# A change to a kernel

A Trainium2 kernel in raw Bass. Each change is traced through the code before it is run; then its result is given, and at the end why.

## The inputs

The reference program's inputs, by name, type and shape:

~~~text
L0_attn_x: float32 [8, 512, 128]
L0_attn_time_decay: float32 [128]
L0_attn_time_first: float32 [128]
L0_attn_W_tm: float32 [128, 384]
L0_attn_g1: float32 [128]
L0_attn_b1: float32 [128]
L0_attn_tmk: float32 [1, 1, 128]
L0_attn_tmv: float32 [1, 1, 128]
L0_attn_tmr: float32 [1, 1, 128]
L0_attn_W_cm: float32 [128, 512]
L0_attn_W_cp: float32 [512, 128]
L0_attn_g2: float32 [128]
L0_attn_b2: float32 [128]
L0_attn_cmk: float32 [1, 1, 128]
L0_attn_cmr: float32 [1, 1, 128]
L0_ffn_Wr: float32 [128, 8]
L0_ffn_br: float32 [8]
L0_ffn_W_up: float32 [4, 128, 341]
L0_ffn_b_up: float32 [4, 341]
L0_ffn_W_down: float32 [8, 341, 128]
L0_ffn_b_down: float32 [8, 128]
~~~

## The kernel

This version passes the check below. Parts that the changes do not touch are left out, as marked.

~~~python
from contextlib import ExitStack
import concourse.bass as bass
from concourse import mybir
ALU = mybir.AluOpType
ACT = mybir.ActivationFunctionType
F32 = mybir.dt.float32
F16 = mybir.dt.float16
BF16 = mybir.dt.bfloat16
I32 = mybir.dt.int32
U32 = mybir.dt.uint32
AX = mybir.AxisListType
PARAMS = ["time_decay", "time_first", "g1", "b1", "tmk", "tmv", "tmr", "g2", "b2", "cmk", "cmr"]
MIXES = ["tmk", "tmv", "tmr", "cmk"]
def rwkv_plus_expert_choice(nc, x, chan_cols, chan_rows, W_tm, W_cm, W_cp, Wr, br, W_up, b_up_t, W_down, b_down, out):
    B, T, C = x.shape
    E = Wr.shape[1]
    NGRP, _, F = W_up.shape
    EG = E // NGRP
    P = 128
    assert C == P and T == 4 * P and E == B and EG == 2
    Q = T // P
    NTOK = B * T
    NF = B * Q
    KTOP = NTOK // E
    NG = KTOP // P
    FJ = [min(P, F - P * j) for j in range((F + P - 1) // P)]
    NJ = W_cm.shape[1] // C
    TP = T + 2
    ROW = C + E
    PAIRS = B // 2
    LN_EPS, WKV_EPS, NEG_INF = 1e-5, 1e-8, -1e38
    LO, HI = 32, KTOP // 32
    TINY, SCALE = 2.0 ** -126, 2.0 ** 100
    EXP_STEPS = (64, 32, 16, 8, 4, 2, 1)
    MAN_BITS = 23
    TURN_STEPS = 7
    assert len(EXP_STEPS) == 7 and 1 + TURN_STEPS * (PAIRS - 1) + 1 == MAN_BITS
    CH = P // E
    W = NTOK // CH
    xn_rows = nc.dram_tensor("xn_rows", [NTOK, ROW], F32, kind="Internal").ap()
    y_base = nc.dram_tensor("y_base", [NTOK, C], F32, kind="Internal").ap()
    x_v = x.rearrange("b (q p) c -> b p q c", q=Q)
    out_v = out.rearrange("b (q p) c -> b p q c", q=Q)
    base_v = y_base.rearrange("(b q p) c -> b p q c", p=P, q=Q)
    rows_v = xn_rows.rearrange("(f p) c -> p f c", p=P)
    ctx = ExitStack()
    with ctx:
        def sb(name, shape, dt=F32):
            return ctx.enter_context(nc.sbuf_tensor(name, shape, dt))
        def pb(name, shape, dt=F32):
            return ctx.enter_context(nc.psum_tensor(name, shape, dt))
        def sem(name):
            return ctx.enter_context(nc.semaphore(name))
        xtok = sb("xtok", [P, B, T])
        htok = sb("htok", [P, B, T])
        xT = sb("xT", [P, B, TP])
        kd = sb("kd", [P, B, T])
        st = sb("st", [P, B, TP])
        vb = sb("vb", [P, B, T])
        rb = sb("rb", [P, B, T])
        ca = sb("ca", [P, B, T])
        cb = sb("cb", [P, B, T])
# ... lines 63 to 66 left out
        col = {n: par[:, i:i + 1] for i, n in enumerate(PARAMS)}
# ... lines 68 to 127 left out
        moe = [pb("moe0", [P, T]), pb("moe1", [P, T])]
# ... lines 129 to 171 left out
        lns_ready = sem("lns_ready")
        e_ready = sem("e_ready")
# ... lines 174 to 202 left out
        yo_added = sem("yo_added")
# ... lines 204 to 206 left out
        z_ready = sem("z_ready")
        rr_ready = sem("rr_ready")
        kk_psum = sem("kk_psum")
        kk_ready = sem("kk_ready")
        sq_ready = sem("sq_ready")
        dve_sq_ready = sem("dve_sq_ready")
        vv_psum = sem("vv_psum")
        x2_ready = sem("x2_ready")
        x2tok_psum = sem("x2tok_psum")
        base_loaded = [sem("base_loaded0"), sem("base_loaded1")]
        res_ready = sem("res_ready")
        out_stored = sem("out_stored")
        loads = [(par[:, :], chan_cols), (wtm[:, :], W_tm),
                 (mixrow[:, :, :], chan_rows.rearrange("(o n) c -> o n c", o=1).broadcast_to([P, len(MIXES), C])),
                 (wr[:, :], Wr), (brc[:, :], br.rearrange("(e o) -> e o", o=1)),
                 (wcm[:, :], W_cm)]
        late = [(wcp[:, :, :], W_cp.rearrange("(j k) c -> k j c", j=NJ)),
                (wup[:, :, :], W_up.rearrange("g h f -> h g f"))]
        for j, fj in enumerate(FJ):
            late.append((bup[0:fj, :, j], b_up_t[P * j:P * j + fj, :]))
            late.append((wdn[0:fj, :, j, :], W_down[:, P * j:P * j + fj, :].rearrange("e f c -> f e c")))
        late.append((wdn[FJ[-1]:FJ[-1] + 1, :, len(FJ) - 1, :], b_down.rearrange("(o e) c -> o e c", o=1)))
        N_LOADS, N_LATE = 16 * len(loads), 16 * len(late)
        parts = [(0, 1), (2, 3, 4), (5, 6, 7)]
        rs_part = {b: n + 1 for n, mine in enumerate(parts) for b in mine}
        ORDER = [("ln", 0), ("ln", 1), ("ln", 2), ("ln", 3), ("eexp", 0), ("eexp", 1), ("eexp", 2), ("fetch", 0),
                 ("eexp", 3), ("widen", 0), ("fetch", 1), ("gates", 0), ("narrow", 0), ("widen", 1),
                 ("gates", 1), ("fetch", 2), ("narrow", 1), ("gates", 2), ("widen", 2), ("gates", 3),
                 ("fetch", 3), ("narrow", 2), ("x1tok", 0), ("widen", 3), ("fetch", 4), ("narrow", 3),
                 ("x1tok", 1), ("widen", 4), ("xn2T", 0), ("rr", 0), ("fetch", 5), ("narrow", 4), ("up", 0),
                 ("squares", 0), ("x1tok", 2), ("widen", 5), ("xn2T", 1), ("rr", 1), ("fetch", 6), ("narrow", 5),
                 ("up", 1), ("squares", 1), ("x1tok", 3), ("down", 0), ("widen", 6), ("fetch", 7), ("narrow", 6),
                 ("up", 2), ("squares", 2), ("down", 1), ("xn2T", 2), ("rr", 2), ("widen", 7), ("up", 3),
                 ("squares", 3), ("down", 2), ("narrow", 7), ("up", 4), ("squares", 4), ("down", 3), ("xn2T", 3),
                 ("rr", 3), ("up", 5), ("squares", 5), ("down", 4), ("up", 6), ("squares", 6), ("down", 5),
                 ("x2tok", 0), ("x2tok", 1), ("up", 7), ("squares", 7), ("x2tok", 2), ("down", 6), ("x2tok", 3),
                 ("x2tok", 4), ("x2tok", 5), ("down", 7), ("x2tok", 6), ("x2tok", 7)]
        SPLIT_FROM = 5
        tp_turn = {}
        for kind, n in ORDER:
            for b in (2 * n, 2 * n + 1) if kind in ("x1tok", "xn2T") else (n,) if kind == "fetch" else ():
                tp_turn[kind, b] = len(tp_turn)
        act_squares = [(b, j) for b in range(B) for j in range(NJ) if b < SPLIT_FROM or j % 2 == 0]
        dve_squares = [(b, j) for b in range(B) for j in range(NJ) if (b, j) not in act_squares]
        def position(b):
            return (0 if b < 2 else len(EXP_STEPS) + 1 + TURN_STEPS * (b // 2 - 1)) + 3 * (b % 2)
        def rsqrt(engine, link, k, part):
            y, t, u = rs[:, 0:k, part], nt[:, 0:k, part], va[:, 0:k, part]
            link(engine.tensor_scalar(y.bitcast(I32), u.bitcast(I32), -0.5, float(0x5F3759DF), ALU.mult, ALU.add))
            for _ in range(3):
                link(engine.tensor_tensor(t, y, y, ALU.mult))
                link(engine.tensor_tensor(t, t, u, ALU.mult))
                link(engine.tensor_scalar(t, t, -0.5, 1.5, ALU.mult, ALU.add))
                link(engine.tensor_tensor(y, y, t, ALU.mult))
        block = ctx.enter_context(nc.Block())
        @block.sync
        def _(sp):
            def tiles(t, b):
                return t[:, b, :].rearrange("p (q c) -> p q c", q=Q)
            for b in range(B):
                sp.dma_start(tiles(xtok, b), x_v[b, :, :, :]).then_inc(x_loaded[b], 16)
            with nc.allow_non_contiguous_dma(reason="a few hundred bias values"):
                for dst, src in late:
                    sp.dma_start(dst, src).then_inc(late_loaded, 16)
            sp.dma_start(y_base.rearrange("(a n) c -> a (n c)", a=16),
                         x.rearrange("b (h t) c -> (b h) (t c)", h=2)).then_inc(base_copied, 16)
            with sp.Fori(0, PAIRS) as i:
                sp.wait_ge(xn_ready, i * 2 + 2)
                sp.dma_start(rows_v[:, bass.ts(i, 2 * Q), 0:C],
                             htok[:, bass.ts(i, 2), :].rearrange("p b (q c) -> p (b q) c", q=Q)).then_inc(rows_stored, 16)
            sp.wait_ge(prob_ready, 1)
            sp.dma_start(rows_v[:, :, C:ROW], prob[:, :, :]).then_inc(probs_stored, 16)
            sp.wait_ge(yo_added, E)
            for s in range(2):
                sp.dma_start(tiles(xtok, s), base_v[s, :, :, :]).then_inc(base_loaded[s], 16)
            with sp.Fori(1, PAIRS) as i:
                for s in range(2):
                    sp.wait_ge(base_loaded[s], i * 16)
                    sp.dma_start(tiles(xtok, i * 2 + s), base_v[i * 2 + s, :, :, :]).then_inc(base_loaded[s], 16)
            with sp.Fori(0, B) as b:
                sp.wait_ge(res_ready, b + 1)
                sp.dma_start(out_v[b, :, :, :], tiles(xtok, b)).then_inc(out_stored, 16)
            sp.wait_ge(out_stored, 16 * B)
            sp.wait_ge(rows_stored, 16 * PAIRS)
            sp.wait_ge(probs_stored, 16)
        @block.gpsimd
        def _(pool):
            n = [0]
            def link(ins):
                n[0] += 1
                ins.then_inc(pool_step, 1)
                pool.wait_ge(pool_step, n[0])
            g = nc.gpsimd
            g.memset(st[:, :, 0:1], NEG_INF)
# ... lines 301 to 316 left out
            for k, mine in enumerate(parts):
                pool.wait_ge(mv_ready, k + 1)
                part = slice(mine[0] * Q, (mine[-1] + 1) * Q)
                g.tensor_scalar(va[:, 0, part], mv[:, part, 1], 1.0, LN_EPS, ALU.mult, ALU.add)
# ... lines 321 to 323 left out
                g.tensor_scalar(nb[:, part], nb[:, part], -1.0, 0.0, ALU.mult, ALU.add).then_inc(rs_ready, 1)
            pool.wait_ge(w_loaded, N_LOADS)
            g.tensor_scalar(om[:, :], par[:, :], -1.0, 1.0, ALU.mult, ALU.add)
            g.tensor_scalar(negw[:, :], col["time_decay"], -1.0, 0.0, ALU.mult, ALU.add)
            g.tensor_scalar(wrow[:, :], wrow[:, :], col["time_decay"], None, ALU.mult)
# ... lines 329 to 331 left out
            pool.sem_inc(weights_ready, 1)
            pool.wait_ge(xp_ready, 1)
            pool.wait_ge(rows_stored, 16 * PAIRS)
            for b in range(B):
                link(g.tensor_scalar(htok[:, b, :], xT[:, b, 0:T], omc["tmr"], None, ALU.mult))
                pool.wait_ge(r_copied, b + 1)
                g.tensor_tensor(rb[:, b, :], rb[:, b, :], htok[:, b, :], ALU.add).then_inc(r_ready, 1)
            pool.wait_ge(probs_stored, 16)
            pool.wait_ge(base_copied, 16)
            pool.wait_ge(idx_ready, 1)
            def gather(e):
                for k in range(NG):
                    g.indirect_dma_start(out=gath[:, e, k, :], out_offset=None, in_=xn_rows[:, :],
                                         in_offset=bass.IndirectOffsetOnAxis(ap=idx[:, e * NG + k:e * NG + k + 1], axis=0),
                                         ).then_inc(gathered[e], 16)
            def scatter(e):
                s = e % 2
                pool.wait_ge(yo_ready, e + 1)
                for k in range(NG):
                    g.indirect_dma_start(out=y_base[:, :],
                                         out_offset=bass.IndirectOffsetOnAxis(ap=idx[:, e * NG + k:e * NG + k + 1], axis=0),
                                         in_=yo[:, s, k, :], in_offset=None, compute_op=ALU.add).then_inc(scattered[s], 16)
            def landed(e):
                pool.wait_ge(scattered[e % 2], 16 * NG * (e // 2 + 1))
                pool.sem_inc(yo_added, 1)
            ahead = 4
            gather(0)
            gather(1)
            pool.wait_ge(idx_ready, 2)
            link(g.memset(mid[:, :, len(FJ) - 1, :], 1.0))
            pool.sem_inc(mid_ones, 1)
            for e in range(2, ahead):
                gather(e)
            for e in range(E):
                if e:
                    landed(e - 1)
                scatter(e)
                if e + ahead < E:
                    gather(e + ahead)
            landed(E - 1)
        @block.scalar
        def _(act):
            a = nc.scalar
            for dst, src in loads:
                act.dma_start(dst, src).then_inc(w_loaded, 16)
            a.preload_act_table_set("natural_log_exp_and_others")
            for b in range(B + 1):
                if b < B:
                    act.wait_ge(xT_psum, b + 1)
                    a.copy(xT[:, b, 1:T + 1], tp[b % 2][:, :]).then_inc(xT_ready, 1)
                if b == 0:
                    act.wait_ge(w_loaded, N_LOADS)
                else:
                    act.wait_ge(lgT_psum, b)
                    a.activation(rb[0:E, b - 1, :], mm[(b - 1) % 2][0:E, :], ACT.Identity, bias=brc[:, 0:1]).then_inc(lgT_ready, 1)
            def h_token_major(b):
                act.wait_ge(rs_ready, rs_part[b])
                act.wait_ge(x_loaded[b], 16)
                for q in range(Q):
                    f = b * Q + q
                    last = a.activation(vb[:, b, P * q:P * q + P], xtok[:, b, P * q:P * q + P], ACT.Identity,
                                        bias=nb[:, f:f + 1], scale=rs[:, 1, f:f + 1])
                last.then_inc(h_ready, 1)
            h_token_major(0)
            act.wait_ge(lmax_ready, 1)
            a.activation(prob[:, :, :], prob[:, :, :], ACT.Exp).then_inc(lexp_ready, 1)
            def h_channel_major(b):
                act.wait_ge(hT_psum, b + 1)
                a.activation(ca[:, b, :], tp[b == 1][:, :], ACT.Identity, bias=col["b1"], scale=col["g1"]).then_inc(hT_ready, 1)
            def copy_r(b):
                act.wait_ge(r_psum, b + 1)
                a.copy(rb[:, b, :], kvr_ps[b % 2][2][:, :]).then_inc(r_copied, 1)
            def abexp(i):
                act.wait_ge(ab_ready, i + 1)
                act.wait_ge(r_psum, 2 * i + 2)
                a.activation(ca[:, 2 * i:2 * i + 2, :], kd[:, 2 * i:2 * i + 2, :], ACT.Relu, bias=negw[:, 0:1])
                a.activation(cb[:, 2 * i:2 * i + 2, :], kd[:, 2 * i:2 * i + 2, :], ACT.Relu, bias=col["time_decay"],
                             scale=-1.0).then_inc(relu_ready, 1)
                act.wait_ge(relu_ready, i + 1)
                a.activation(ca[:, 2 * i:2 * i + 2, :], ca[:, 2 * i:2 * i + 2, :], ACT.Exp, scale=-1.0)
                a.activation(cb[:, 2 * i:2 * i + 2, :], cb[:, 2 * i:2 * i + 2, :], ACT.Exp, scale=-1.0).then_inc(abexp_ready, 1)
            h_channel_major(0)
            h_token_major(1)
# ... lines 415 to 422 left out
            def ln(i):
                act.wait_ge(s_ready, 2 * i + 2)
                a.activation(st[:, 2 * i:2 * i + 2, 0:T], st[:, 2 * i:2 * i + 2, 0:T], ACT.Ln,
                             bias=weps[:, 0:1]).then_inc(lns_ready, 1)
            def eexp(i):
                act.wait_ge(e_ready, i + 1)
                a.activation(ca[:, 2 * i:2 * i + 2, :], ca[:, 2 * i:2 * i + 2, :], ACT.Exp, scale=-1.0)
                a.activation(cb[:, 2 * i:2 * i + 2, :], cb[:, 2 * i:2 * i + 2, :], ACT.Exp).then_inc(eexp_ready, 1)
            def gates(i):
                act.wait_ge(e_ready, i + 1)
                if i == 0:
                    act.wait_ge(r_ready, B)
                a.activation(kd[:, 2 * i:2 * i + 2, :], kd[:, 2 * i:2 * i + 2, :], ACT.Sigmoid, bias=col["time_first"])
                a.activation(rb[:, 2 * i:2 * i + 2, :], rb[:, 2 * i:2 * i + 2, :], ACT.Sigmoid).then_inc(gates_ready, 1)
            def fetch(e):
                n = tp_turn["fetch", e]
                act.wait_ge(tp_filled, n + 1)
                if e == 0:
                    act.wait_ge(idx_psum, 2)
                a.copy(xg[:, e % 2, :], tp[n % 2][:, :]).then_inc(tp_copied, 1)
            def widen(e):
                if e == 0:
                    act.wait_ge(mid_ones, 1)
                    act.wait_ge(late_loaded, N_LATE)
                for j, fj in enumerate(FJ):
                    act.wait_ge(up_psum, e * len(FJ) + (j + 1))
                    a.activation(mid[0:fj, e % 2, j, :], moe[j % 2][0:fj, :], ACT.Silu,
                                 bias=bup[0:fj, e // EG, j:j + 1]).then_inc(mid_ready, 1)
            def narrow(e):
                act.wait_ge(down_psum, e + 1)
                if e >= 2:
                    act.wait_ge(yo_added, e - 1)
                for k in range(NG):
                    last = a.activation(yo[:, e % 2, k, :], moe[1][:, C * k:C * k + C], ACT.Copy,
                                        scale=gath[:, e, k, C + e:C + e + 1])
                last.then_inc(yo_ready, 1)
            def x1tok(i):
                for b in (2 * i, 2 * i + 1):
                    n = tp_turn["x1tok", b]
                    act.wait_ge(tp_filled, n + 1)
                    a.copy(ca[:, b, :], tp[n % 2][:, :]).then_inc(tp_copied, 1)
            def xn2T(i):
                for b in (2 * i, 2 * i + 1):
                    n = tp_turn["xn2T", b]
                    act.wait_ge(tp_filled, n + 1)
                    a.activation(rb[:, b, :], tp[n % 2][:, :], ACT.Identity, bias=col["b2"], scale=col["g2"])\
                        .then_inc(tp_copied, 1)
            def rr(i):
                act.wait_ge(z_ready, i + 1)
                a.activation(cb[:, 2 * i:2 * i + 2, :], cb[:, 2 * i:2 * i + 2, :], ACT.Sigmoid).then_inc(rr_ready, 1)
            def squares(b):
                for j in range(NJ):
                    if (b, j) not in act_squares:
                        continue
                    n, z = act_squares.index((b, j)), rel[:, b % 2, j, :]
                    act.wait_ge(kk_ready, b * NJ + (j + 1))
                    a.activation(z, z, ACT.Relu).then_inc(act_step, 1)
                    act.wait_ge(act_step, n + 1)
                    a.activation(z, z, ACT.Square).then_inc(sq_ready, 1)
            for kind, n in ORDER:
                {"ln": ln, "eexp": eexp, "gates": gates, "fetch": fetch, "widen": widen, "narrow": narrow, "x1tok": x1tok, "xn2T": xn2T, "rr": rr,
                 "squares": squares}.get(kind, lambda n: None)(n)
        @block.vector
        def _(dve):
            v = nc.vector
            steps = [0]
            per = [0, 0]
            def link(ins):
                per[0] += 1
                ins.then_inc(dve_step, 1)
                dve.wait_ge(dve_step, per[1] + (steps[0] + per[0]))
            def turn(i, size):
                steps[0] += per[0] if not isinstance(per[1], int) or per[1] == 0 else 0
                per[0], per[1] = 0, i * size
            def turned(size, turns):
                assert per[0] == size, (per[0], size)
                steps[0] += size * turns
                per[0], per[1] = 0, 0
            def statistics(t, b):
                for q in range(Q):
                    last = v.bn_stats(stats[:, b * Q + q, :], t[:, b, P * q:P * q + P])
                return last
            def aggregate(b):
                for q in range(Q):
                    last = v.bn_aggr(mv[:, b * Q + q, :], stats[:, b * Q + q, :])
                return last
            def normalise(dst, src, b, k):
                for q in range(Q):
                    f = b * Q + q
                    last = v.tensor_scalar(dst[:, b, P * q:P * q + P], src[:, b, P * q:P * q + P], mv[:, f, 0:1],
                                           rs[:, k, f:f + 1], ALU.subtract, ALU.mult)
                return last
            for n in range(len(parts) + 1):
# ... lines 516 to 522 left out
                    last.then_inc(mv_ready, 1)
                if n >= 1:
                    dve.wait_ge(rs_ready, n)
                    for b in parts[n - 1]:
                        normalise(htok, xtok, b, 0).then_inc(xn_ready, 1)
            def mix(dst, b, name, psum, psum_sem, ready, first=0):
                dve.wait_ge(psum_sem, b + (1 + first))
                v.scalar_tensor_tensor(dst[:, b, :], xT[:, b, 0:T], omc[name], psum[:, :],
                                       ALU.mult, ALU.add).then_inc(ready, 1)
            def coefficients(i):
                d = kd[:, bass.ts(i, 2), :]
                v.tensor_scalar(ca[:, bass.ts(i, 2), :], d, col["time_decay"], 0.0, ALU.subtract, ALU.max)
                v.tensor_scalar(cb[:, bass.ts(i, 2), :], d, col["time_decay"], 0.0, ALU.subtract, ALU.min)\
                    .then_inc(e_ready, 1)
            dve.wait_ge(logits_psum, B)
            link(v.tensor_reduce(rmax[:, :], lg, AX.X, ALU.max))
            v.tensor_tensor(prob[:, :, :], lg, rmax[:, :].unsqueeze(2).broadcast_to([P, NF, E]), ALU.subtract)\
                .then_inc(lmax_ready, 1)
            dve.wait_ge(xT_ready, B)
            v.tensor_copy(xT[:, :, 0:1], xT[:, :, 1:2]).then_inc(xp_ready, 1)
            dve.wait_ge(lexp_ready, 1)
            link(v.tensor_reduce(rmax[:, :], prob[:, :, :], AX.X, ALU.add))
            link(v.reciprocal(rmax[:, :], rmax[:, :]))
# ... lines 546 to 551 left out
            def reach():
                with nc.allow_low_precision(reason="counts up to 256 are exact in bfloat16"):
                    v.tensor_scalar(hit[:, :], pE[:, :], cand[:, 0:1], 0.0, ALU.is_ge, ALU.add, accum_out=cnt[:, 0:1])\
                        .then_inc(cnt_ready, 1)
            def exponent_step(n):
                dve.wait_ge(count_psum, n + 1)
                h = EXP_STEPS[n] / 2
                if h >= 1:
                    link(v.tensor_scalar(ok[:, :], cps, KTOP - 0.5, 2.0 ** h - 2.0 ** -h, ALU.is_ge, ALU.mult))
                    link(v.scalar_tensor_tensor(cand[:, :], ok[:, :], 2.0 ** -h, cand[:, :], ALU.add, ALU.mult))
                    reach()
            def mantissa_step(n):
                dve.wait_ge(count_psum, n + len(EXP_STEPS) + 1)
                link(v.tensor_scalar(ok[:, :], cps, KTOP - 0.5, 0.5, ALU.is_ge, ALU.subtract))
                link(v.scalar_tensor_tensor(cand[:, :], ok[:, :], delta[:, 0:1], cand[:, :], ALU.mult, ALU.add))
                reach()
                v.tensor_scalar(delta[:, :], delta[:, :], 0.5, None, ALU.mult)
            def running_max(b):
                dve.wait_ge(k_ready, b + 1)
                v.tensor_tensor_scan(st[:, b, 1:T + 1], wrow[:, :], kd[:, b, :], NEG_INF,
                                     ALU.add, ALU.max).then_inc(m_ready, 1)
            def below_max(i):
                dve.wait_ge(m_ready, i * 2 + 2)
                v.tensor_tensor(kd[:, bass.ts(i, 2), :], kd[:, bass.ts(i, 2), :], st[:, bass.ts(i, 2), 0:T], ALU.subtract)\
                    .then_inc(ab_ready, 1)
            def mix_k(b, s):
                mix(kd, b, "tmk", kvr_ps[s][0], k_psum, k_ready)
            def mix_v(b, s):
                mix(vb, b, "tmv", kvr_ps[s][1], v_psum, v_ready)
# ... lines 581 to 618 left out
            def exp_sum(b):
                dve.wait_ge(abexp_ready, b // 2 + 1)
                v.tensor_tensor_scan(st[:, b, 1:T + 1], ca[:, b, :], cb[:, b, :], 1.0, ALU.mult, ALU.add)\
                    .then_inc(s_ready, 1)
# ... lines 623 to 646 left out
            link(v.tensor_copy(lo16[:, :], slot_lo[:, :]))
            dve.wait_ge(rows_stored, 16 * PAIRS)
            dve.wait_ge(h_ready, B)
            dve.wait_ge(r_ready, B)
            def experts_half(t, g):
                return t.rearrange("p (l n) -> p l n", l=2)[:, :, P // 2 * g:P // 2 * (g + 1)]
            def one_hot_hi(g):
                for h in range(HI):
                    last = v.tensor_scalar(experts_half(oh_hi[:, h, :], g), experts_half(hi16[:, :], g), float(h), None,
                                           ALU.is_equal)
                link(last)
                oh = oh_hi.rearrange("p h (l n) -> p h l n", l=2)
                for l in range(2):
                    half = slice(P // 2 * g, P // 2 * (g + 1))
                    v.tensor_tensor(oh[:, :, l, half], oh[:, :, l, half],
                                    centred[:, P * l:P * l + P][:, half].unsqueeze(1).broadcast_to([P, HI, P // 2]), ALU.mult)
            def one_hot_lo(g):
                for l in range(LO):
                    last = v.tensor_scalar(experts_half(oh_lo[:, l, :], g), experts_half(lo16[:, :], g), float(l), None,
                                           ALU.is_equal)
                last.then_inc(onehot_ready, 1)
            def indices(g):
                dve.wait_ge(idx_psum, g + 1)
                f_v = idxf[:, :].rearrange("l (e h) -> l e h", e=E)[:, E // 2 * g:E // 2 * (g + 1), :]
                link(v.tensor_scalar(f_v, idx_ps[:, E // 2 * g:E // 2 * (g + 1), :], float(NTOK // 2), None, ALU.add))
                f_g = idxf[:, :].rearrange("l (n j) -> l n j", j=P // LO)
                half = slice(E * NG // 2 * g, E * NG // 2 * (g + 1))
                for j in range(P // LO):
                    last = v.tensor_copy(idx[LO * j:LO * j + LO, half], f_g[:, half, j])
                last.then_inc(idx_ready, 1)
            one_hot_hi(0)
            one_hot_lo(0)
            one_hot_hi(1)
            exp_sum(2)
            indices(0)
            one_hot_lo(1)
            for b in range(3, B):
                exp_sum(b)
            def above_state(i):
                dve.wait_ge(lns_ready, i + 1)
                link(v.tensor_tensor(kd[:, bass.ts(i, 2), :], kd[:, bass.ts(i, 2), :], st[:, bass.ts(i, 2), 0:T], ALU.subtract))
                coefficients(i)
            above_state(0)
            indices(1)
            with dve.Fori(1, PAIRS) as i:
                turn(i - 1, 1)
                above_state(i)
            turned(1, PAIRS - 1)
            dve.wait_ge(lns_ready, PAIRS)
            link(v.memset(st[:, :, 0:1], 0.0))
            with dve.Fori(0, PAIRS) as i:
                turn(i, 1)
                dve.wait_ge(eexp_ready, i + 1)
                link(v.tensor_tensor(cb[:, bass.ts(i, 2), :], cb[:, bass.ts(i, 2), :], vb[:, bass.ts(i, 2), :], ALU.mult))
                for s in range(2):
                    b = i * 2 + s
                    v.tensor_tensor_scan(st[:, b, 1:T + 1], ca[:, b, :], cb[:, b, :], 0.0, ALU.mult, ALU.add)\
                        .then_inc(aa_ready, 1)
            turned(1, PAIRS)
            def attended(i):
                pr = slice(2 * i, 2 * i + 2)
                dve.wait_ge(gates_ready, i + 1)
                dve.wait_ge(aa_ready, i * 2 + 2)
                y, aa, x1 = ca[:, pr, :], st[:, pr, 0:T], xT[:, pr, 1:T + 1]
                link(v.tensor_tensor(y, vb[:, pr, :], aa, ALU.subtract))
                link(v.tensor_tensor(y, y, kd[:, pr, :], ALU.mult))
                link(v.tensor_tensor(y, y, aa, ALU.add))
                link(v.tensor_tensor(y, y, rb[:, pr, :], ALU.mult))
                link(v.tensor_tensor(x1, y, x1, ALU.add))
                v.tensor_copy(xT[:, pr, 0:1], xT[:, pr, T:T + 1]).then_inc(x1_ready, 1)
            def normalise_x1(i):
                mine = (2 * i, 2 * i + 1)
                for b in mine:
                    dve.wait_ge(tp_copied, tp_turn["x1tok", b] + 1)
                    last = statistics(ca, b)
                link(last)
# ... lines 723 to 728 left out
                for b in mine:
                    normalise(ca, ca, b, 0).then_inc(xn2_ready, 1)
            def mix_terms(i):
                pr = slice(2 * i, 2 * i + 2)
                xp = xT[:, pr, 0:T]
                v.tensor_scalar(kd[:, pr, :], xp, omc["cmk"], None, ALU.mult)
                link(v.tensor_scalar(cb[:, pr, :], xp, omc["cmr"], None, ALU.mult))
            def receptance(i):
                pr = slice(2 * i, 2 * i + 2)
                dve.wait_ge(tp_copied, tp_turn["xn2T", 2 * i + 1] + 1)
                v.scalar_tensor_tensor(cb[:, pr, :], rb[:, pr, :], col["cmr"], cb[:, pr, :], ALU.mult, ALU.add)\
                    .then_inc(z_ready, 1)
            def square(b, j):
                z = rel[:, b % 2, j, :]
                dve.wait_ge(kk_ready, NJ * b + j + 1)
                v.scalar_tensor_tensor(z, z, 0.0, z, ALU.max, ALU.mult).then_inc(dve_sq_ready, 1)
            def hidden(b):
                if b >= 2:
                    dve.wait_ge(vv_psum, b - 1)
                for j in range(NJ):
                    n = NJ * b + j
                    dve.wait_ge(kk_psum, n + 1)
                    v.tensor_tensor(rel[:, b % 2, j, :], kk_ps[n % 3][:, :], kd[:, b, :], ALU.add).then_inc(kk_ready, 1)
                    if (b, j - 1) in dve_squares:
                        square(b, j - 1)
                if (b, NJ - 1) in dve_squares:
                    square(b, NJ - 1)
            def x2(b):
                dve.wait_ge(vv_psum, b + 1)
                dve.wait_ge(rr_ready, b // 2 + 1)
                link(v.tensor_tensor(st[:, b, 0:T], mv_ps[:, :], cb[:, b, :], ALU.mult))
                v.tensor_tensor(st[:, b, 0:T], st[:, b, 0:T], xT[:, b, 1:T + 1], ALU.add).then_inc(x2_ready, 1)
            def result(b):
                dve.wait_ge(x2tok_psum, b + 1)
                dve.wait_ge(base_loaded[b % 2], 16 * (b // 2 + 1))
                v.tensor_tensor(xtok[:, b, :], xtok[:, b, :], moe[b % 2][:, :], ALU.add).then_inc(res_ready, 1)
            for stage, n in [(attended, 0), (attended, 1), (mix_terms, 0), (normalise_x1, 0), (attended, 2),
                             (receptance, 0), (mix_terms, 1), (normalise_x1, 1), (hidden, 0), (attended, 3),
                             (receptance, 1), (hidden, 1), (mix_terms, 2), (normalise_x1, 2), (x2, 0), (hidden, 2),
                             (receptance, 2), (x2, 1), (hidden, 3), (mix_terms, 3), (normalise_x1, 3), (x2, 2),
                             (hidden, 4), (receptance, 3), (x2, 3), (hidden, 5), (x2, 4), (hidden, 6), (x2, 5),
                             (result, 0), (hidden, 7), (result, 1), (result, 2), (x2, 6), (result, 3), (result, 4),
                             (result, 5), (x2, 7), (result, 6), (result, 7)]:
                stage(n)
        @block.tensor
        def _(pe):
            t = nc.tensor
            def wait(s, value):
                if value > 0:
                    pe.wait_ge(s, value)
            pe.wait_ge(consts_ready, 1)
            def logits(b):
                if b == 0:
                    pe.wait_ge(w_loaded, N_LOADS)
                wait(xT_ready, b + 1)
                wait(lgT_ready, b - 1)
                t.matmul(mm[b % 2][0:E, :], wr[:, :], xT[:, b, 1:T + 1], start=True, stop=True).then_inc(lgT_psum, 1)
            def logits_token_major(b):
                wait(lgT_ready, b + 1)
                for q in range(Q):
                    last = t.transpose(lg[:, Q * b + q, :], rb[0:E, b, P * q:P * q + P], ident[0:E, 0:E])
                last.then_inc(logits_psum, 1)
            for b in range(B + 2):
                if b < B:
                    wait(xn_ready, b + 1)
                    wait(xT_ready, b - 1)
                    for q in range(Q):
                        last = t.transpose(tp[b % 2][:, P * q:P * q + P], htok[:, b, P * q:P * q + P], ident[:, :])
# ... lines 797 to 801 left out
            def h_transposed(b):
                wait(h_ready, b + 1)
                wait(hT_ready, 1 if b == 2 else b if b > 2 else 0)
                for q in range(Q):
                    last = t.transpose(tp[b == 1][:, P * q:P * q + P], vb[:, b, P * q:P * q + P], ident[:, :])
                last.then_inc(hT_psum, 1)
            def kvr(b, n):
                ready, done = ((k_ready, k_psum), (v_ready, v_psum), (r_copied, r_psum))[n]
                wait(hT_ready, b + 1)
                wait(ready, b - 1)
                t.matmul(kvr_ps[b % 2][n][:, :], wtm[:, C * n:C * n + C], ca[:, b, :], start=True, stop=True).then_inc(done, 1)
            h_transposed(0)
            pe.wait_ge(weights_ready, 1)
# ... lines 815 to 848 left out
            def transposed(kind, b, src):
                n = tp_turn[kind, b]
                wait(tp_copied, n - 1)
                for q in range(Q):
                    last = t.transpose(tp[n % 2][:, P * q:P * q + P], src[:, P * q:P * q + P], ident[:, :])
                last.then_inc(tp_filled, 1)
            def fetch(e):
                pe.wait_ge(gathered[e], 16 * NG)
                n = tp_turn["fetch", e]
                wait(tp_copied, n - 1)
                for k in range(NG):
                    last = t.transpose(tp[n % 2][:, P * k:P * k + P], gath[:, e, k, 0:C], ident[:, :])
                last.then_inc(tp_filled, 1)
            def widen(e):
# ... lines 863 to 865 left out
                for j, fj in enumerate(FJ):
                    if j == 0:
                        wait(mid_ready, len(FJ) * e)
                    if j == 1:
                        wait(yo_ready, e)
                    if j == 2:
                        wait(mid_ready, len(FJ) * e + 1)
                    t.matmul(moe[j % 2][0:fj, :], wup[:, e // EG, P * j:P * j + fj], xg[:, e % 2, :],
                             start=True, stop=True).then_inc(up_psum, 1)
            def narrow(e):
                wait(mid_ready, len(FJ) * (e + 1))
                for k in range(NG):
                    for j, fj in enumerate(FJ):
                        rows = fj + (j == len(FJ) - 1)
                        last = t.matmul(moe[1][:, C * k:C * k + C], mid[0:rows, e % 2, j, P * k:P * k + P],
                                        wdn[0:rows, e, j, :], start=(j == 0), stop=(j == len(FJ) - 1))
                last.then_inc(down_psum, 1)
            def x1tok(i):
                pe.wait_ge(x1_ready, i + 1)
                for b in (2 * i, 2 * i + 1):
                    transposed("x1tok", b, xT[:, b, 1:T + 1])
            def xn2T(i):
                for b in (2 * i, 2 * i + 1):
                    pe.wait_ge(xn2_ready, b + 1)
                    transposed("xn2T", b, ca[:, b, :])
            def up(b):
                wait(tp_copied, tp_turn["xn2T", b] + 1)
                for j in range(NJ):
                    n = NJ * b + j
                    wait(kk_ready, n - 2)
                    t.matmul(kk_ps[n % 3][:, :], wcm[:, C * j:C * j + C], rb[:, b, :], start=True, stop=True).then_inc(kk_psum, 1)
            def down(b):
                wait(x2_ready, b)
                for j in range(NJ):
                    if (b, j) in act_squares:
                        wait(sq_ready, act_squares.index((b, j)) + 1)
                    else:
                        wait(dve_sq_ready, dve_squares.index((b, j)) + 1)
                    last = t.matmul(mv_ps[:, :], wcp[:, j, :], rel[:, b % 2, j, :], start=(j == 0), stop=(j == NJ - 1))
                last.then_inc(vv_psum, 1)
            def x2tok(b):
                pe.wait_ge(x2_ready, b + 1)
                wait(yo_ready, E)
                wait(res_ready, b - 1)
                for q in range(Q):
                    last = t.transpose(moe[b % 2][:, P * q:P * q + P], st[:, b, P * q:P * q + P], ident[:, :])
                last.then_inc(x2tok_psum, 1)
            for kind, n in ORDER:
                {"fetch": fetch, "widen": widen, "narrow": narrow, "x1tok": x1tok, "xn2T": xn2T, "up": up, "down": down, "x2tok": x2tok}\
                    .get(kind, lambda n: None)(n)
def kernel(**inputs):
    import numpy as _np
    import concourse.bacc as _bacc
# ... lines 919 to 932 left out
    for name, a in laid_out.items():
        a = _np.ascontiguousarray(a)
        arrays[f"in_{name}"] = a
        args.append(nc.dram_tensor(f"in_{name}", a.shape, _mybir.dt.from_np(a.dtype), kind="ExternalInput").ap())
    shape = laid_out["x"].shape
    args.append(nc.dram_tensor("out_0", shape, _mybir.dt.float32, kind="ExternalOutput").ap())
# ... lines 939 to 942 left out
~~~

## The check

Each version is built for the chip and then run in the instruction-level simulator with its race detector on. The run must end, and the outputs must be finite and agree with the reference within bounds. A version can fail by a data race, a semaphore race, a deadlock, NaN or inf, wrong values, a read of memory that it has not written, or a refusal by the build. The simulator fills memory that was never written with NaN and refuses most reads of bytes that still belong to an earlier tile.

## Change 1, to the kernel above

~~~diff
--- before.py
+++ after.py
@@ -38,10 +38,9 @@
     CH = P // E
     W = NTOK // CH
     xn_rows = nc.dram_tensor("xn_rows", [NTOK, ROW], F32, kind="Internal").ap()
-    y_base = nc.dram_tensor("y_base", [NTOK, C], F32, kind="Internal").ap()
     x_v = x.rearrange("b (q p) c -> b p q c", q=Q)
     out_v = out.rearrange("b (q p) c -> b p q c", q=Q)
-    base_v = y_base.rearrange("(b q p) c -> b p q c", p=P, q=Q)
+    out_rows = out.rearrange("b t c -> (b t) c")
     rows_v = xn_rows.rearrange("(f p) c -> p f c", p=P)
     ctx = ExitStack()
     with ctx:
@@ -213,9 +212,8 @@
         vv_psum = sem("vv_psum")
         x2_ready = sem("x2_ready")
         x2tok_psum = sem("x2tok_psum")
-        base_loaded = [sem("base_loaded0"), sem("base_loaded1")]
-        res_ready = sem("res_ready")
-        out_stored = sem("out_stored")
+        x2tok_ready = sem("x2tok_ready")
+        out_added = sem("out_added")
         loads = [(par[:, :], chan_cols), (wtm[:, :], W_tm),
                  (mixrow[:, :, :], chan_rows.rearrange("(o n) c -> o n c", o=1).broadcast_to([P, len(MIXES), C])),
                  (wr[:, :], Wr), (brc[:, :], br.rearrange("(e o) -> e o", o=1)),
@@ -229,19 +227,20 @@
         N_LOADS, N_LATE = 16 * len(loads), 16 * len(late)
         parts = [(0, 1), (2, 3, 4), (5, 6, 7)]
         rs_part = {b: n + 1 for n, mine in enumerate(parts) for b in mine}
-        ORDER = [("ln", 0), ("ln", 1), ("ln", 2), ("ln", 3), ("eexp", 0), ("eexp", 1), ("eexp", 2), ("fetch", 0),
-                 ("eexp", 3), ("widen", 0), ("fetch", 1), ("gates", 0), ("narrow", 0), ("widen", 1),
-                 ("gates", 1), ("fetch", 2), ("narrow", 1), ("gates", 2), ("widen", 2), ("gates", 3),
-                 ("fetch", 3), ("narrow", 2), ("x1tok", 0), ("widen", 3), ("fetch", 4), ("narrow", 3),
-                 ("x1tok", 1), ("widen", 4), ("xn2T", 0), ("rr", 0), ("fetch", 5), ("narrow", 4), ("up", 0),
-                 ("squares", 0), ("x1tok", 2), ("widen", 5), ("xn2T", 1), ("rr", 1), ("fetch", 6), ("narrow", 5),
-                 ("up", 1), ("squares", 1), ("x1tok", 3), ("down", 0), ("widen", 6), ("fetch", 7), ("narrow", 6),
-                 ("up", 2), ("squares", 2), ("down", 1), ("xn2T", 2), ("rr", 2), ("widen", 7), ("up", 3),
-                 ("squares", 3), ("down", 2), ("narrow", 7), ("up", 4), ("squares", 4), ("down", 3), ("xn2T", 3),
-                 ("rr", 3), ("up", 5), ("squares", 5), ("down", 4), ("up", 6), ("squares", 6), ("down", 5),
-                 ("x2tok", 0), ("x2tok", 1), ("up", 7), ("squares", 7), ("x2tok", 2), ("down", 6), ("x2tok", 3),
-                 ("x2tok", 4), ("x2tok", 5), ("down", 7), ("x2tok", 6), ("x2tok", 7)]
-        SPLIT_FROM = 5
+        ORDER = [("ln", 0), ("ln", 1), ("ln", 2), ("ln", 3), ("gates", 0), ("eexp", 0), ("eexp", 1),
+                 ("gates", 1), ("fetch", 0), ("eexp", 2), ("widen", 0), ("eexp", 3), ("gates", 2), ("narrow", 0),
+                 ("fetch", 1), ("fetch", 2), ("widen", 1), ("narrow", 1), ("fetch", 3), ("widen", 2),
+                 ("x1tok", 0), ("narrow", 2), ("widen", 3), ("narrow", 3), ("fetch", 4), ("x1tok", 1),
+                 ("x1tok", 2), ("fetch", 5), ("xn2T", 0), ("widen", 4), ("fetch", 6), ("gates", 3),
+                 ("narrow", 4), ("up", 0), ("squares", 0), ("widen", 5), ("xn2T", 1), ("narrow", 5),
+                 ("fetch", 7), ("up", 1), ("squares", 1), ("widen", 6), ("down", 0), ("rr", 0), ("x1tok", 3),
+                 ("narrow", 6), ("up", 2), ("squares", 2), ("widen", 7), ("down", 1), ("narrow", 7), ("xn2T", 2),
+                 ("rr", 1), ("up", 3), ("squares", 3), ("down", 2), ("x2tok", 0), ("xn2T", 3), ("x2tok", 1),
+                 ("rr", 2), ("up", 4), ("squares", 4), ("x2tok", 2), ("down", 3), ("up", 5), ("squares", 5),
+                 ("down", 4), ("rr", 3), ("x2tok", 3), ("up", 6), ("squares", 6), ("down", 5), ("up", 7),
+                 ("squares", 7), ("down", 6), ("x2tok", 4), ("x2tok", 5), ("down", 7), ("x2tok", 6),
+                 ("x2tok", 7)]
+        SPLIT_FROM = 6
         tp_turn = {}
         for kind, n in ORDER:
             for b in (2 * n, 2 * n + 1) if kind in ("x1tok", "xn2T") else (n,) if kind == "fetch" else ():
@@ -255,6 +254,10 @@
             link(engine.tensor_scalar(y.bitcast(I32), u.bitcast(I32), -0.5, float(0x5F3759DF), ALU.mult, ALU.add))
             for _ in range(3):
                 link(engine.tensor_tensor(t, y, y, ALU.mult))
+                if engine is nc.vector:
+                    link(engine.scalar_tensor_tensor(t, t, -0.5, u, ALU.mult, ALU.mult))
+                    link(engine.scalar_tensor_tensor(y, t, 1.5, y, ALU.add, ALU.mult))
+                    continue
                 link(engine.tensor_tensor(t, t, u, ALU.mult))
                 link(engine.tensor_scalar(t, t, -0.5, 1.5, ALU.mult, ALU.add))
                 link(engine.tensor_tensor(y, y, t, ALU.mult))
@@ -268,7 +271,7 @@
             with nc.allow_non_contiguous_dma(reason="a few hundred bias values"):
                 for dst, src in late:
                     sp.dma_start(dst, src).then_inc(late_loaded, 16)
-            sp.dma_start(y_base.rearrange("(a n) c -> a (n c)", a=16),
+            sp.dma_start(out.rearrange("b (h t) c -> (b h) (t c)", h=2),
                          x.rearrange("b (h t) c -> (b h) (t c)", h=2)).then_inc(base_copied, 16)
             with sp.Fori(0, PAIRS) as i:
                 sp.wait_ge(xn_ready, i * 2 + 2)
@@ -276,17 +279,6 @@
                              htok[:, bass.ts(i, 2), :].rearrange("p b (q c) -> p (b q) c", q=Q)).then_inc(rows_stored, 16)
             sp.wait_ge(prob_ready, 1)
             sp.dma_start(rows_v[:, :, C:ROW], prob[:, :, :]).then_inc(probs_stored, 16)
-            sp.wait_ge(yo_added, E)
-            for s in range(2):
-                sp.dma_start(tiles(xtok, s), base_v[s, :, :, :]).then_inc(base_loaded[s], 16)
-            with sp.Fori(1, PAIRS) as i:
-                for s in range(2):
-                    sp.wait_ge(base_loaded[s], i * 16)
-                    sp.dma_start(tiles(xtok, i * 2 + s), base_v[i * 2 + s, :, :, :]).then_inc(base_loaded[s], 16)
-            with sp.Fori(0, B) as b:
-                sp.wait_ge(res_ready, b + 1)
-                sp.dma_start(out_v[b, :, :, :], tiles(xtok, b)).then_inc(out_stored, 16)
-            sp.wait_ge(out_stored, 16 * B)
             sp.wait_ge(rows_stored, 16 * PAIRS)
             sp.wait_ge(probs_stored, 16)
         @block.gpsimd
@@ -348,7 +340,7 @@
                 s = e % 2
                 pool.wait_ge(yo_ready, e + 1)
                 for k in range(NG):
-                    g.indirect_dma_start(out=y_base[:, :],
+                    g.indirect_dma_start(out=out_rows,
                                          out_offset=bass.IndirectOffsetOnAxis(ap=idx[:, e * NG + k:e * NG + k + 1], axis=0),
                                          in_=yo[:, s, k, :], in_offset=None, compute_op=ALU.add).then_inc(scattered[s], 16)
             def landed(e):
@@ -369,6 +361,11 @@
                 if e + ahead < E:
                     gather(e + ahead)
             landed(E - 1)
+            for b in range(B):
+                pool.wait_ge(x2tok_ready, b + 1)
+                g.dma_start(out_v[b, :, :, :], ca[:, b, :].rearrange("p (q c) -> p q c", q=Q),
+                            accum_op=ALU.add).then_inc(out_added, 16)
+            pool.wait_ge(out_added, 16 * B)
         @block.scalar
         def _(act):
             a = nc.scalar
@@ -479,9 +476,17 @@
                     a.activation(z, z, ACT.Relu).then_inc(act_step, 1)
                     act.wait_ge(act_step, n + 1)
                     a.activation(z, z, ACT.Square).then_inc(sq_ready, 1)
+            def x2tok(b):
+                act.wait_ge(x2tok_psum, b + 1)
+                a.copy(ca[:, b, :], moe[b % 2][:, :]).then_inc(x2tok_ready, 1)
+            table = "ln and exp"
             for kind, n in ORDER:
+                if kind in ("ln", "eexp") and table != "ln and exp":
+                    a.preload_act_table_set("natural_log_exp_and_others")
+                table = {"ln": "ln and exp", "eexp": "ln and exp", "widen": "silu", "gates": "sigmoid",
+                         "rr": "sigmoid"}.get(kind, table)
                 {"ln": ln, "eexp": eexp, "gates": gates, "fetch": fetch, "widen": widen, "narrow": narrow, "x1tok": x1tok, "xn2T": xn2T, "rr": rr,
-                 "squares": squares}.get(kind, lambda n: None)(n)
+                 "squares": squares, "x2tok": x2tok}.get(kind, lambda n: None)(n)
         @block.vector
         def _(dve):
             v = nc.vector
@@ -529,11 +534,6 @@
                 dve.wait_ge(psum_sem, b + (1 + first))
                 v.scalar_tensor_tensor(dst[:, b, :], xT[:, b, 0:T], omc[name], psum[:, :],
                                        ALU.mult, ALU.add).then_inc(ready, 1)
-            def coefficients(i):
-                d = kd[:, bass.ts(i, 2), :]
-                v.tensor_scalar(ca[:, bass.ts(i, 2), :], d, col["time_decay"], 0.0, ALU.subtract, ALU.max)
-                v.tensor_scalar(cb[:, bass.ts(i, 2), :], d, col["time_decay"], 0.0, ALU.subtract, ALU.min)\
-                    .then_inc(e_ready, 1)
             dve.wait_ge(logits_psum, B)
             link(v.tensor_reduce(rmax[:, :], lg, AX.X, ALU.max))
             v.tensor_tensor(prob[:, :, :], lg, rmax[:, :].unsqueeze(2).broadcast_to([P, NF, E]), ALU.subtract)\
@@ -680,29 +680,21 @@
             exp_sum(2)
             indices(0)
             one_hot_lo(1)
-            for b in range(3, B):
-                exp_sum(b)
             def above_state(i):
+                pr = slice(2 * i, 2 * i + 2)
                 dve.wait_ge(lns_ready, i + 1)
-                link(v.tensor_tensor(kd[:, bass.ts(i, 2), :], kd[:, bass.ts(i, 2), :], st[:, bass.ts(i, 2), 0:T], ALU.subtract))
-                coefficients(i)
-            above_state(0)
-            indices(1)
-            with dve.Fori(1, PAIRS) as i:
-                turn(i - 1, 1)
-                above_state(i)
-            turned(1, PAIRS - 1)
-            dve.wait_ge(lns_ready, PAIRS)
-            link(v.memset(st[:, :, 0:1], 0.0))
-            with dve.Fori(0, PAIRS) as i:
-                turn(i, 1)
+                link(v.tensor_tensor(kd[:, pr, :], kd[:, pr, :], st[:, pr, 0:T], ALU.subtract))
+                v.tensor_scalar(ca[:, pr, :], kd[:, pr, :], col["time_decay"], 0.0, ALU.subtract, ALU.max)
+                v.tensor_scalar(cb[:, pr, :], kd[:, pr, :], col["time_decay"], 0.0, ALU.subtract, ALU.min)\
+                    .then_inc(e_ready, 1)
+            def recurrence(i):
+                pr = slice(2 * i, 2 * i + 2)
+                v.memset(st[:, pr, 0:1], 0.0)
                 dve.wait_ge(eexp_ready, i + 1)
-                link(v.tensor_tensor(cb[:, bass.ts(i, 2), :], cb[:, bass.ts(i, 2), :], vb[:, bass.ts(i, 2), :], ALU.mult))
-                for s in range(2):
-                    b = i * 2 + s
+                link(v.tensor_tensor(cb[:, pr, :], cb[:, pr, :], vb[:, pr, :], ALU.mult))
+                for b in (2 * i, 2 * i + 1):
                     v.tensor_tensor_scan(st[:, b, 1:T + 1], ca[:, b, :], cb[:, b, :], 0.0, ALU.mult, ALU.add)\
                         .then_inc(aa_ready, 1)
-            turned(1, PAIRS)
             def attended(i):
                 pr = slice(2 * i, 2 * i + 2)
                 dve.wait_ge(gates_ready, i + 1)
@@ -758,17 +750,15 @@
                 dve.wait_ge(rr_ready, b // 2 + 1)
                 link(v.tensor_tensor(st[:, b, 0:T], mv_ps[:, :], cb[:, b, :], ALU.mult))
                 v.tensor_tensor(st[:, b, 0:T], st[:, b, 0:T], xT[:, b, 1:T + 1], ALU.add).then_inc(x2_ready, 1)
-            def result(b):
-                dve.wait_ge(x2tok_psum, b + 1)
-                dve.wait_ge(base_loaded[b % 2], 16 * (b // 2 + 1))
-                v.tensor_tensor(xtok[:, b, :], xtok[:, b, :], moe[b % 2][:, :], ALU.add).then_inc(res_ready, 1)
-            for stage, n in [(attended, 0), (attended, 1), (mix_terms, 0), (normalise_x1, 0), (attended, 2),
-                             (receptance, 0), (mix_terms, 1), (normalise_x1, 1), (hidden, 0), (attended, 3),
-                             (receptance, 1), (hidden, 1), (mix_terms, 2), (normalise_x1, 2), (x2, 0), (hidden, 2),
-                             (receptance, 2), (x2, 1), (hidden, 3), (mix_terms, 3), (normalise_x1, 3), (x2, 2),
-                             (hidden, 4), (receptance, 3), (x2, 3), (hidden, 5), (x2, 4), (hidden, 6), (x2, 5),
-                             (result, 0), (hidden, 7), (result, 1), (result, 2), (x2, 6), (result, 3), (result, 4),
-                             (result, 5), (x2, 7), (result, 6), (result, 7)]:
+            for stage, n in [(exp_sum, 3), (above_state, 0), (indices, 1), (exp_sum, 4), (exp_sum, 5),
+                             (above_state, 1), (exp_sum, 6), (exp_sum, 7), (above_state, 2), (above_state, 3),
+                             (recurrence, 0), (recurrence, 1), (attended, 0), (recurrence, 2), (recurrence, 3),
+                             (attended, 1), (attended, 2), (normalise_x1, 0), (mix_terms, 0), (normalise_x1, 1),
+                             (hidden, 0), (attended, 3), (receptance, 0), (hidden, 1), (normalise_x1, 2),
+                             (mix_terms, 1), (x2, 0), (hidden, 2), (normalise_x1, 3), (x2, 1), (mix_terms, 2),
+                             (hidden, 3), (receptance, 1), (x2, 2), (hidden, 4), (receptance, 2), (x2, 3),
+                             (hidden, 5), (mix_terms, 3), (receptance, 3), (x2, 4), (hidden, 6), (x2, 5), (hidden, 7),
+                             (x2, 6), (x2, 7)]:
                 stage(n)
         @block.tensor
         def _(pe):
@@ -906,7 +896,7 @@
             def x2tok(b):
                 pe.wait_ge(x2_ready, b + 1)
                 wait(yo_ready, E)
-                wait(res_ready, b - 1)
+                wait(x2tok_ready, b - 1)
                 for q in range(Q):
                     last = t.transpose(moe[b % 2][:, P * q:P * q + P], st[:, b, P * q:P * q + P], ident[:, :])
                 last.then_inc(x2tok_psum, 1)
~~~

### Trace

**1. Hunks in order.**
- DRAM: `y_base` and `base_v` go; `out_rows` is a view of `out`.
- Semaphores `base_loaded`, `res_ready`, `out_stored` go; `x2tok_ready`, `out_added` come.
- `ORDER` is permuted for PE and ACT; `SPLIT_FROM` goes from 5 to 6.
- `rsqrt` on the vector engine fuses two pairs of ops.
- SP copies `x` into `out`; its base loads and final stores go.
- Pool scatters into `out_rows`, then adds `ca[:, b, :]` to `out` by eight accumulating DMAs.
- ACT gains `x2tok` (moe bank to `ca`) and table preloads.
- DVE: `coefficients` is inlined, loops become `above_state(i)` and `recurrence(i)`, the column-0 memset of `st` is per pair, `result` goes, and the stage list is permuted and takes in the calls of `exp_sum` from 3 on, `above_state`, `indices(1)` and `recurrence`.
- PE `x2tok` waits on `x2tok_ready`.

**2. DRAM `out`: who writes, in what order?** SP's copy increments `base_copied` by 16, and Pool has `pool.wait_ge(base_copied, 16)` before any gather or scatter. Scatter e is preceded by `landed(e - 1)`, e.g. e=1 waits `scattered[0]` >= 16*NG, and e=7 waits `scattered[0]` >= 16*NG*4. The k DMAs within an expert carry different index columns, as before. After the loop `landed(E - 1)` waits `scattered[1]` >= 16*NG*4, and `landed(6)` covered the other counter. The Trainium skill (DMA page) warns that an accumulate beside another access to the same bytes loses writes; here every scatter has fully landed before the first final add. The eight adds name disjoint b. They share `out_added`, but the only wait is for the full 128, so no partial count is trusted. Closed.

**3. Is the accumulating DMA legal?** It is fp32 SBUF to fp32 DRAM, issued from `g`. The Trainium skill (DMA page) ties accumulate to the software path, which is GpSimd. The destination pattern p, q, c names each element once. `out_rows` merges contiguous axes, so rows are b*T+t, the numbering of the old table. Values: x plus expert sums plus x2, as the old `result` gave.

**4. `ca` as the staging buffer.** Before ACT `x2tok(b)` writes `ca[:, b, :]`, the last reader is PE's `transposed("xn2T", b, ca[:, b, :])`. For b=0, 4 and 7 that precedes x2tok(b) in `ORDER`; `x2tok_psum` comes from later PE instructions, and matmuls complete in order. DVE's normalisation precedes PE through `xn2_ready`. Pool waits `x2tok_ready` b+1. Nothing writes `ca[:, b, :]` afterwards. Closed.

**5. moe banks.** x2tok(0) overwrites moe[0] last read by ACT widen(7); PE narrow(7) waited `mid_ready` 3*8 if FJ has three entries, generally len(FJ)*8. moe[1] is closed by `wait(yo_ready, E)`. For b=2 `x2tok_ready` >= 1 means ACT finished b=0; b=7 waits 6, meaning b=5. Same bank parity, closed.

**6. tp turns and `xg`.** New turns: fetch0..3 are 0..3, x1tok b0,b1 are 4,5, fetch4 is 6, b2..b5 are 7..10, fetch5 is 11, xn2T b0,b1 are 12,13, fetch6 is 14, b2,b3 are 15,16, fetch7 is 17, x1tok b6,b7 are 18,19, xn2T b4..b7 are 20..23. PE and ACT walk the same list. Does fetch(2) before widen(1) clobber `xg` slot 0? Its previous reader is widen(0), earlier on PE than fetch(2)'s transposes, and ACT waits for `tp_filled`. Fetch 5 likewise follows widen 3, fetch 7 follows widen 5. Each narrow(e) precedes widen(e+1), so `wait(yo_ready, e)` can be met. `widen` on PE is partly left out.

**7. Deadlock, front.** ACT's ln(3) needs `s_ready` 8. DVE before exp_sum(7) needs lns 1 and 2, which follow exp_sum(1) and exp_sum(3), and `idx_psum` 2, after `one_hot_lo(1)`; the index matmuls are left out. Then above_state(2) and (3) follow. ACT gates(0), eexp(0), eexp(1), gates(1) need e_ready 1 and 2. recurrence(2) needs eexp_ready 3; recurrence(3) needs eexp(3), behind widen(0), whose gather and `mid_ones` need indices(0) and indices(1), already done. attended(2) needs gates(2), after eexp(3), before any x1tok on ACT. Closed.

**8. Deadlock, middle.** gates(3) sits after fetch(6); attended(3) follows hidden(0). ACT up to gates(3) needs attended(0..2) and normalise_x1(0), all before hidden(0). hidden(0) needs up(0), with `tp_copied` 13. up(1) needs 16, from normalise_x1(1), before hidden(0). rr(0) needs receptance(0), before x2(0). down(1) needs x2_ready 1, present without up(3). ACT rr(1) needs receptance(1), behind hidden(3), hence PE up(3); PE reaches it after xn2T(2) and never waits for rr(1) there.

**9. Deadlock, tail.** rr(2) is behind hidden(4): PE passes down(2) (x2(1)), x2tok(0), xn2T(3), x2tok(1), up(4). xn2T b6 waits `tp_copied` 21, met by ACT xn2T(2). rr(3) is behind hidden(5) and mix_terms(3); down(4) needs x2(3), which needs rr_ready 2. hidden(7) needs vv_psum 6, down(5), before up(7). down(7) needs x2(6), which needs down(6) and rr(3). All move.

**10. DVE same-engine hazards.** Does the memset in `recurrence(i)` hit live data? ACT's ln(i) wrote column 0 and above_state(i) read it through a linked op; both are finished. The memset is followed by a linked multiply before the scan, and attended waits `aa_ready`. above_state's first op is linked before `ca` and `cb` read `kd`; `e_ready` orders both gates and eexp. The `kd` that gates rewrites is read afterwards only by attended. mix_terms(0) reads `xT` column 0, copied by attended(0): linked ops of attended(1) lie between. mix_terms(1) follows normalise_x1(2), mix_terms(3) follows hidden(5). Each hidden follows its mix_terms. Closed.

**11. Counters and values.** No staged loop remains in this region, so `link` counts unrolled instructions from `turned`'s zeroed state. The fused Newton step is (y*y*-0.5)*u, then (t+1.5)*y, equal to the old form; normalise_x1's call is partly left out, but each op is linked. `act_squares` and `dve_squares` both derive from 6, and PE indexes the same lists. Preloads change only the active table: gates(0) to eexp(0), gates(1) to eexp(2) and widen(0) to eexp(3) each get one.

**12. Weighing.** No fault was met. The riskiest new access is the final accumulate into `out` beside the scatters; `landed(E - 1)` closes it, and `pool.wait_ge(x2tok_ready, b + 1)` closes its source. Remaining risk lies in left-out lines and the builder's handling of the `accum_op` argument. A pass is forecast.

Verdict before the run: it passes the check (chance of passing: 82 in 100).

### Result

The version passed the check.

## Why change 1 passed

A near version deadlocked:

~~~text
DeadlockException: Deadlock detected!
simulate(): machine quiescent with 44 timeline(s) still parked — deadlock:
  core 0 I-1520: parked on SemWait { wait: SyncWait { sync_type: semaphore, id: 145, ant_name: Some("gates_ready"), wait_mode: sem_ge_imm, wait_value: Some(1), wait_reg: None }, receive_overhead_ns: 11 }
  core 0 I-2520: parked on SemWait { wait: SyncWait { sync_type: semaphore, id: 182, ant_name: Some("tp_copied"), wait_mode: sem_ge_imm, wait_value: Some(1), wait_reg: None }, receive_overhead_ns: 29 }
[cut]
~~~

From that version to this one (the hunks that bear on the fault; 11 others are left out):

~~~diff
--- before.py
+++ after.py
@@ -752,15 +751,13 @@
                 link(v.tensor_tensor(st[:, b, 0:T], mv_ps[:, :], cb[:, b, :], ALU.mult))
                 v.tensor_tensor(st[:, b, 0:T], st[:, b, 0:T], xT[:, b, 1:T + 1], ALU.add).then_inc(x2_ready, 1)
-            def result(b):
-                dve.wait_ge(x2tok_psum, b + 1)
-                dve.wait_ge(base_loaded[b % 2], 16 * (b // 2 + 1))
-                v.tensor_tensor(xtok[:, b, :], xtok[:, b, :], moe[b % 2][:, :], ALU.add).then_inc(res_ready, 1)
-            for stage, n in [(attended, 0), (attended, 1), (attended, 2), (normalise_x1, 0), (mix_terms, 0),
-                             (normalise_x1, 1), (hidden, 0), (attended, 3), (receptance, 0), (hidden, 1),
-                             (normalise_x1, 2), (mix_terms, 1), (x2, 0), (hidden, 2), (normalise_x1, 3), (x2, 1),
-                             (mix_terms, 2), (hidden, 3), (receptance, 1), (x2, 2), (result, 0), (hidden, 4),
-                             (result, 1), (result, 2), (receptance, 2), (x2, 3), (hidden, 5), (mix_terms, 3),
-                             (receptance, 3), (x2, 4), (hidden, 6), (result, 3), (x2, 5), (hidden, 7), (x2, 6),
-                             (result, 4), (result, 5), (x2, 7), (result, 6), (result, 7)]:
+            for stage, n in [(exp_sum, 3), (above_state, 0), (indices, 1), (exp_sum, 4), (exp_sum, 5),
+                             (above_state, 1), (exp_sum, 6), (exp_sum, 7), (above_state, 2), (above_state, 3),
+                             (recurrence, 0), (recurrence, 1), (attended, 0), (recurrence, 2), (recurrence, 3),
+                             (attended, 1), (attended, 2), (normalise_x1, 0), (mix_terms, 0), (normalise_x1, 1),
+                             (hidden, 0), (attended, 3), (receptance, 0), (hidden, 1), (normalise_x1, 2),
+                             (mix_terms, 1), (x2, 0), (hidden, 2), (normalise_x1, 3), (x2, 1), (mix_terms, 2),
+                             (hidden, 3), (receptance, 1), (x2, 2), (hidden, 4), (receptance, 2), (x2, 3),
+                             (hidden, 5), (mix_terms, 3), (receptance, 3), (x2, 4), (hidden, 6), (x2, 5), (hidden, 7),
+                             (x2, 6), (x2, 7)]:
                 stage(n)
         @block.tensor
~~~

The easiest break is the Vector call sequence. The change deletes `for b in range(3, B):` with its `exp_sum(b)`, `above_state(0)`, `indices(1)` and both `Fori` loops, leaving only definitions in their place. The first entries of the new stage list make those calls again, from `(exp_sum, 3), (above_state, 0), (indices, 1)` to `(recurrence, 3)`, with `attended` after the recurrence of its pair.

The near version shows what they prevent. Its list begins `(attended, 0), (attended, 1), (attended, 2)`, and the printed hunk shows no such call elsewhere; the 11 hunks left out are said not to bear on the fault. So `above_state` never increments `e_ready`, and ACT's `gates(0)` cannot increment `gates_ready`. The message shows the wait on `gates_ready` for 1, which is `attended(0)`. `s_ready` also stops at 3, so ACT likely parks in `ln(1)`, which needs 4, before any `fetch` copy. That explains the park on `tp_copied` for 1; it is likely on PE, at its first wait for a fetched tile.

The deciding rule comes from the code: every awaited count needs a called producer ahead of the waiter. The message confirms it. DRAM order in this version also holds: `landed(E - 1)` completes the scatters before the accumulating DMAs, as the DMA skill page requires.

On a chip. No chip run of this version is shown, and a pass in the simulator leaves that open.

The trace in hindsight. The forecast was right. Step 7 decided it: it follows `exp_sum`, `above_state`, `indices(1)` and `recurrence` in list order through `e_ready` and `eexp_ready`. It does not say that the list is now the only place that makes these calls, from `exp_sum(3)` on.

Step 8 is false in "up(1) needs 16": `tp_turn["xn2T", 1]` is 13, so `up(1)` waits for `tp_copied` 14. Normalisation of the second pair is still needed, because `("xn2T", 1)` precedes `("up", 1)` on PE.

Steps 6, 7 and 11 touch left-out lines in `widen`, the index matmuls and `normalise_x1`. The pass settles the doubt about `accum_op` and the left-out waits for the build and simulator only.

To carry over. When a change turns inline producer code into functions called from a stage list, check that every stage is actually listed and stands before the waits that consume its semaphores.
